# A change to a kernel

A Trainium2 kernel in raw Bass. Each change is traced through the code before it is run; then its result is given, and at the end why.

## The inputs

From the reference program:

~~~python
kernel_name = 'mk_recurrent_d2_jaxref_r8_4e01af'
~~~

The reference program's inputs, by name, type and shape:

~~~text
L0_attn_x: float32 [4, 1024, 128]
L0_attn_W_in: float32 [512, 128]
L0_attn_conv_w: float32 [256, 1, 4]
L0_attn_conv_b: float32 [256]
L0_attn_W_x: float32 [32, 256]
L0_attn_W_dt: float32 [256, 256]
L0_attn_b_dt: float32 [256]
L0_attn_A_log: float32 [16]
L0_attn_D_param: float32 [256]
L0_attn_W_out: float32 [128, 256]
L0_attn_ln_g: float32 [256]
L0_attn_ln_b: float32 [256]
L0_ffn_wg: float32 [128, 8]
L0_ffn_W: float32 [8, 128, 128]
L0_ffn_b: float32 [8, 128]
L1_attn_Wq: float32 [128, 128]
L1_attn_bq: float32 [128]
L1_attn_Wk: float32 [128, 128]
L1_attn_bk: float32 [128]
L1_attn_Wv: float32 [128, 128]
L1_attn_bv: float32 [128]
L1_attn_Wo: float32 [128, 128]
L1_attn_bo: float32 [128]
L1_ffn_gate_w: float32 [128, 8]
L1_ffn_w1: float32 [8, 128, 512]
L1_ffn_w2: float32 [8, 512, 128]
~~~

## The kernel

This version passes the check below. Parts that the changes do not touch are left out, as marked.

~~~python
from contextlib import ExitStack
import numpy as np
import concourse.bass as bass
from concourse import mybir
F32 = mybir.dt.float32
BF16 = mybir.dt.bfloat16
I32 = mybir.dt.int32
ALU = mybir.AluOpType
ACT = mybir.ActivationFunctionType
AX_X = mybir.AxisListType.X
P = 128
B, T, D = 4, 1024, 128
NBLK = T // P
HALF = T // 2
# ... lines 15 to 20 left out
H, HD = 16, 8
# ... lines 22 to 24 left out
PARTS = 96
LOWEST = float(np.finfo(np.float32).min)
ONE_BITS = 29
def mixed_layers(nc, t, out):
    with ExitStack() as ctx:
# ... lines 30 to 33 left out
        ps = ctx.enter_context(nc.psum_tensor("ps", [P, 8, HALF], F32))
        def banks(b, n, parts=P):
            return ps[0:parts, b:b + n, :].rearrange("p b c -> p (b c)")
# ... lines 37 to 41 left out
        ident = sb("ident", [P, P])
# ... lines 43 to 105 left out
        cos = sb("cos", [P, T])
        sin = sb("sin", [P, T])
        w_qk = sb("w_qk", [P, 4, P])
        b_qk = sb("b_qk", [P, 5])
        w_v = sb("w_v", [P, P])
        b_v = sb("b_v", [P, P])
        w_o = sb("w_o", [P, P])
        xT = sb("xT", [P, T])
        q_op = sb("q_op", [PARTS, H, T], BF16)
# ... lines 115 to 121 left out
        o_T = sb("o_T", [P, T])
        rsum = sb("rsum", [P, NBLK, HG])
        att = sb("att", [P, NBLK, P])
        attT = sb("attT", [P, T])
        s1T = sb("s1T", [P, T])
        w1 = [sb(f"w1_{i}", [P, HID]) for i in range(2)]
        w2 = [sb(f"w2_{i}", [P, HID // P, D]) for i in range(2)]
        acc_bf = sb("acc_bf", [P, T], BF16)
        silu_bf = sb("silu_bf", [P, T], BF16)
        gpad = sb("gpad", [P, NBLK, PARTS])
        gparts1 = sb("gparts1", [PARTS, T], BF16)
# ... lines 133 to 135 left out
        step = sb("step", [P, B, E], I32)
# ... lines 137 to 140 left out
        flat = [t_[:].rearrange("p h t -> p (h t)") for t_ in big]
        rot = [flat[0][:, j * T:(j + 1) * T] for j in range(2)]
        qk_parts = [f[:, n:n + 3 * T // 2].bitcast(BF16).rearrange("p (j t) -> p j t", j=3)
                    for f, n in ((flat[0], 2 * T), (flat[1], 0))]
        hid = [flat[1][:, 3 * HALF + j * HALF:3 * HALF + (j + 1) * HALF] for j in range(4)]
        weighted = flat[1][:, 7 * HALF:8 * HALF]
# ... lines 147 to 154 stand in the diff
        sems = {}
        def S(name):
            if name not in sems:
                sems[name] = sem(name)
            return sems[name]
        loads = [
            (ident[:], t["ident"]), (before_tok[:], t["before_tok"]), (pick[:], t["pick"]),
# ... lines 162 to 178 left out
        EXP_AHEAD = 5
# ... lines 180 to 184 left out
        def alone(engine):
            engine.sem_inc(S("passed"), 1)
        cols = [slice(c * HALF, (c + 1) * HALF) for c in range(2)]
        block = ctx.enter_context(nc.Block())
        @block.sync
        def _(sp):
            for b in range(B):
                sp.dma_start(x_all[:, b], t["x"][b].rearrange("(k p) d -> p k d", p=P)).then_inc(S("x_loaded"), 16)
            for dst, src in loads:
                sp.dma_start(dst, src).then_inc(S("w_loaded"), 16)
            sp.wait_ge(S("probs_ready"), 2)
            for dst, src in loads1:
                sp.dma_start(dst, src).then_inc(S("w1_loaded"), 16)
            def store_parts(b, i):
# ... lines 199 to 211 stand in the diff
                        part = parts_dram[i, (j // 3, j % 3)[i]].rearrange("(h d) t -> d h t", d=HD)
                        sp.dma_start(op[j * HD:(j + 1) * HD, hh], part[:, hh]).then_inc(S(f"ops_loaded{h0}"), 16)
                store_parts(b, 0)
                sp.wait_ge(S("parts_stored0"), 16 * b + 16)
                load_ops(q_op, 0, 0)
                store_parts(b, 1)
                sp.wait_ge(S("parts_stored1"), 16 * b + 16)
                load_ops(k_op, 1, 0)
                load_ops(q_op, 0, H // 2)
                load_ops(k_op, 1, H // 2)
                with sp.Fori(1, E // 2) as e2:
                    for i in range(2):
                        e = e2 * 2 + i
                        sp.wait_ge(S("hid_used"), 8 * (b * E + e) - 8 + HID_AHEAD)
                        sp.dma_start(w1[i][:], t["w1"][e]).then_inc(S(f"expert_loaded{i}"), 16)
                        sp.dma_start(w2[i][:], t["w2"][e].rearrange("(m p) d -> p m d", p=P)).then_inc(S(f"expert_loaded{i}"), 16)
                sp.wait_ge(S("top_parts_ready"), b + 1)
# ... lines 229 to 236 stand in the diff
            pool.wait_ge(S("w_loaded"), N_LOADS)
            for k in range(TAPS):
                i = nc.gpsimd.tensor_tensor(w_tap[:, k, :], w_in[:, 0:DI], tap_b[:, k, :], ALU.mult)
            i.then_inc(S("taps_ready"), 1)
            pool.sem_inc(S("hc_ready"), 2)
            def times_c(i, n):
# ... lines 243 to 245 left out
                nc.gpsimd.tensor_tensor(hc[i][:, 0, DVE_PART:], hs[i][:, 0, DVE_PART:], c_sb[i][:, DVE_PART:], ALU.mult)
                nc.gpsimd.tensor_tensor(hc[i][:, 1], hs[i][:, 1], c_sb[i][:], ALU.mult).then_inc(S("hc_ready"), 1)
            with pool.Fori(0, B) as b:
                for n, h in enumerate((1, 0)):
                    pool.wait_ge(S("u1_ready"), 2 * b + n + 1)
                    nc.gpsimd.tensor_tensor(hc[0][:, h], hs[1][:, h], dA[0][:, h], ALU.subtract).then_inc(S("lost_ready"), 1)
# ... lines 252 to 254 left out
            with pool.Fori(0, B) as b:
                pool.wait_ge(S("acc_zero"), b + 1)
                alone(pool)
                with pool.Fori(0, E) as e:
                    for c in range(2):
# ... lines 260 to 262 left out
                        nc.gpsimd.tensor_tensor(acc[:, cols[c]], acc[:, cols[c]], weighted, ALU.add).then_inc(S("acc_done"), 1)
        @block.scalar
        def _(act):
# ... lines 266 to 268 left out
            act.sem_inc(S("c_ready"), 1)
            act.wait_ge(S("setup"), 1)
            def norms(n):
                act.wait_ge(S("var_ready"), n + 1)
                A(std[:], mv[:, :, 1], ACT.Sqrt, bias=eps_col[:]).then_inc(S("std_ready"), 1)
                for b in range(B):
                    act.wait_ge(S("xnT_ps"), n * B + b + 1)
                    A(xnT_all[:, b, TAPS - 1:], banks(2 * (b % 3), 2), ACT.Copy).then_inc(S("xnT_ready"), 1)
# ... lines 277 to 282 left out
            def keep_c(i, n):
                act.wait_ge(S("c_ps"), n + 1)
                act.wait_ge(S("hc_ready"), n + 1)
                A(c_sb[i][:], banks(2, 2), ACT.Copy).then_inc(S("c_ready"), 1)
            def front(b):
                act.wait_ge(S("conv_ps"), 2 * b + 1)
                A(xc[:, 0, :], banks(0, 2), ACT.Silu, bias=conv_b[:, 0:1]).then_inc(S("xc_ready"), 1)
                act.wait_ge(S("gateT_ps"), b + 1)
                A(gateT[:], banks(6, 2, E), ACT.Copy)
                A(gparts[:], banks(6, 2, PARTS), ACT.Copy).then_inc(S("part1"), 1)
                act.wait_ge(S("conv_ps"), 2 * b + 2)
                A(xc[:, 1, :], banks(4, 2), ACT.Silu, bias=conv_b[:, 1:2]).then_inc(S("xc_ready"), 1)
                act.wait_ge(S("rest_ready"), 2 * b + 1)
                A(gparts[32:64, :], rest[32:64, :], ACT.Copy)
                A(mid[64:96, :], rest[64:96, :], ACT.Copy).then_inc(S("part2"), 1)
            def middle(b):
                for n, h in enumerate((1, 0)):
                    act.wait_ge(S("dt_ps"), 2 * b + 2)
                    if h == 0:
                        act.wait_ge(S("relu_ready"), 2 * b + 1)
                    A(dt_[:, h, :], banks(2 + 2 * h, 2), ACT.Abs, bias=b_dt[:, h:h + 1]).then_inc(S("abs_ready"), 1)
                for n, h in enumerate((1, 0)):
                    act.wait_ge(S("abs_ready"), 2 * b + n + 1)
                    A(dA[0][:, h], dt_[:, h], ACT.Exp, scale=-1.0).then_inc(S("u_ready"), 1)
                for n, h in enumerate((1, 0)):
                    act.wait_ge(S("u_ready"), 2 * b + n + 1)
                    A(dA[1][:, h], dA[0][:, h], ACT.Ln, bias=1.0).then_inc(S("ln_ready"), 1)
                act.wait_ge(S("bc_ps"), b + 1)
                A(bc[:], banks(0, 2, PARTS), ACT.Copy).then_inc(S("part1"), 1)
                for h in range(NH2):
                    i = A(skip[:, h, :], xc[:, h, :], ACT.Identity, scale=d_par[:, h:h + 1], bias=ln_b[:, h:h + 1])
                i.then_inc(S("skip_ready"), 1)
                act.wait_ge(S("rest_ready"), 2 * b + 2)
                A(bc[32:64, :], rest[32:64, :], ACT.Copy)
                A(mid[64:96, :], rest[64:96, :], ACT.Copy).then_inc(S("part2"), 1)
                act.wait_ge(S("dt_ready"), 2 * b + 2)
                for i in range(2):
                    decay(i, i, b * NS + i)
                act.wait_ge(S("ffn_done"), b * E + E + 2)
                A(s_gT[:], banks(6, 2), ACT.Silu).then_inc(S("s_g_ready"), 1)
                for i in range(2):
                    keep_c(i, b * NS + i)
                with act.Fori(1, NS // 2) as s2:
                    for i in range(2):
                        decay(i, s2 * 2 + i, b * NS + s2 * 2 + i)
                        keep_c(i, b * NS + s2 * 2 + i)
            def tail(b):
                act.wait_ge(S("summed"), b * NS + NS + 2)
                for c in range(2):
                    A(hs[0][:, :, cols[c]], y_ps(c), ACT.Copy).then_inc(S("y_ready"), 1)
                for c in range(2):
                    act.wait_ge(S("yc_ready"), 2 * b + c + 1)
                    A(dA[0][:, :, cols[c]], hs[1][:, :, cols[c]], ACT.Square).then_inc(S("sq_ready"), 1)
                for c in range(2):
                    act.wait_ge(S("yvar_ps"), 2 * b + c + 1)
                    A(c_sb[0][:, cols[c]], ps[:, 2 + c, :], ACT.Ln, bias=eps_col[:]).then_inc(S("lnvar"), 1)
                for c in range(2):
                    act.wait_ge(S("lnvar"), 2 * b + c + 1)
                    A(c_sb[1][:, cols[c]], c_sb[0][:, cols[c]], ACT.Exp, scale=-0.5).then_inc(S("yrstd_ready"), 1)
                for c in range(2):
                    act.wait_ge(S("z_ps"), 2 * b + c + 1)
                    A(zs[:, :, cols[c]], y_ps(c), ACT.Silu).then_inc(S("zs_ready"), 1)
            norms(0)
            front(0)
            with act.Fori(0, B - 1) as b:
                middle(b)
                tail(b)
                front(b + 1)
            middle(B - 1)
            tail(B - 1)
            norms(1)
            act.sem_inc(S("s_half"), HALF_AHEAD)
# ... lines 355 to 372 stand in the diff
                    act.wait_ge(S("top_done"), n - 3 + TOP_AHEAD)
                    A(half_sb[k % 4], ps[:, 3 + k % 2, :], ACT.Copy).then_inc(S("s_half"), 1)
                def expert(n, between):
                    for c in range(2):
                        act.wait_ge(S("gate1_ps"), 2 * n + c + 1)
                        act.wait_ge(S("acc_done"), 2 * n + c + 1)
                        A(gate_sb[c], ps[:, 5 + c, :], ACT.Copy).then_inc(S("gate_sb_ready"), 1)
                        between(c, 0)
                        for q in range(4):
                            u = 8 * n + 4 * c + q
                            act.wait_ge(S("hid_ps"), u + 1)
                            act.wait_ge(S("hid_used"), u - 3 + HID_AHEAD)
# ... lines 385 to 394 stand in the diff
                expert(b * E + 1, nothing)
                with act.Fori(1, E // 2 - 1) as e2:
                    for i in range(2):
                        def halves_between(c, step):
                            for u in ((), range(2), range(2, 6), range(6, 10), range(10, 16))[step]:
# ... lines 400 to 402 left out
                A(top_parts[:, 0, :], ps[:, 0, 0:P], ACT.Copy).then_inc(S("top_part1"), 1)
                act.wait_ge(S("top_rest_ready"), b + 1)
                A(top_parts[:, 1, :], top_rest[:], ACT.Copy).then_inc(S("top_part2"), 1)
                for e in (E - 2, E - 1):
                    expert(b * E + e, nothing)
                def exps(i, m):
                    act.wait_ge(S("pv_done"), m + 1)
                    for j in range(HG):
                        act.wait_ge(S("sT_ps"), m * HG + j + 1)
                        A(big[i][:, j, :], banks(2 * TILE[i * HG + j], 2), ACT.Exp, scale=HD ** -0.5).then_inc(S("exp_done"), 1)
                def keep_o(ng):
                    act.wait_ge(S("pv_done"), ng * 8 + 8 + 2)
                    A(o_T[:], banks(6, 2), ACT.Copy).then_inc(S("o_ready"), 1)
                def exp_group(g, first=False):
# ... lines 417 to 421 left out
                    with act.Fori(1, NBLK // 2) as k2:
                        for i in range(2):
                            exps(i, m0 + k2 * 2 + i)
                act.wait_ge(S("acc_done"), 2 * E * b + 2 * E + 2)
                exp_group(0, first=True)
# ... lines 427 to 439 stand in the diff
            V.memset(eps_col[:], EPS)
            V.memset(ones_bf[:], 1.0)
            V.memset(zeros_bf[:], 0.0)
# ... lines 443 to 446 left out
            V.tensor_scalar(a_neg[:], a_exp[:], -1.0, None, ALU.mult).then_inc(S("setup"), 1)
            dve.sem_inc(S("scanned"), 2)
            dve.sem_inc(S("b_used"), 1)
            dve.sem_inc(S("c_used"), 1)
            dve.sem_inc(S("parts_ready"), 1)
            dve.sem_inc(S("dt_seen"), 1)
            dve.sem_inc(S("x1_ready"), 1)
# ... lines 454 to 474 left out
            def router(n, result):
# ... lines 476 to 479 left out
                V.tensor_tensor(lg[:], logits, over(m8[:], 2, E), ALU.subtract).then_inc(S("lg_ready"), 1)
                dve.wait_ge(S("ex_ready"), n + 1)
                V.tensor_reduce(s8[:], ex[:], AX_X, ALU.add).then_inc(S("s8_ready"), 1)
# ... lines 483 to 485 left out
                V.tensor_tensor(result, ex[:], over(r8[:], 2, E), ALU.mult).then_inc(S("probs_ready"), 1)
                dve.wait_ge(S("probs_ready"), n + 1)
            def second_parts(parts, bank, n):
                dve.wait_ge(S("part1"), n + 1)
                dve.wait_ge(S("parts_ready"), n + 1)
                V.tensor_tensor(rest[:], banks(bank, 2, PARTS), parts[:], ALU.subtract).then_inc(S("rest_ready"), 1)
            def third_parts(parts, n):
                dve.wait_ge(S("rest_ready"), n + 1)
                dve.wait_ge(S("part2"), n + 1)
                V.tensor_tensor(parts[64:96, :], rest[64:96, :], mid[64:96, :], ALU.subtract).then_inc(S("parts_ready"), 1)
            def times_c(i, n):
# ... lines 497 to 499 left out
                V.tensor_tensor(hc[i][:, 0, 0:DVE_PART], hs[i][:, 0, 0:DVE_PART], banks(2, 2)[:, 0:DVE_PART],
                                ALU.mult).then_inc(S("c_used"), 1)
            def scan_step(i, n, first=False):
# ... lines 503 to 505 left out
                V.tensor_tensor(hs[i][:], xc[:], over(banks(0, 2), 1, NH2), ALU.mult).then_inc(S("b_used"), 1)
# ... lines 507 to 511 left out
                V.tensor_tensor_scan(h, dA[i][:].rearrange("p h t -> p (h t)"), h, 0.0,
                                     ALU.mult, ALU.add).then_inc(S("scanned"), 1)
# ... lines 514 to 520 left out
            V.tensor_tensor(eqw[:], eqw[:], over(rank_w[:], 1, B * NBLK), ALU.mult).then_inc(S("eqw_ready"), 1)
# ... lines 522 to 528 left out
            V.scalar_tensor_tensor(kept[:], ps[:, 7, 0:B * NBLK * E].rearrange("p (k e) -> p k e", e=E), float(CAP0),
                                   choice[:], ALU.is_lt, ALU.mult).then_inc(S("kept_ready"), 1)
# ... lines 531 to 533 left out
            def front(b):
                for g in range(3):
                    i = V.tensor_scalar(gate0[:, :, 32 * g:32 * g + E], gates0[:, b], 1.0, None, ALU.mult)
                i.then_inc(S("gate0_ready"), 1)
            def middle(b):
                def expert_in(*experts):
                    for e in experts:
                        dve.wait_ge(S("gate_ps"), b * E + e + 1)
                        dve.wait_ge(S("ffn_done"), b * E + e + 1)
                        V.tensor_tensor(xg[e % 2][:], xnT_all[:, b, TAPS - 1:], banks(2 + 2 * (e % 2), 2),
                                        ALU.mult).then_inc(S("xg_ready"), 1)
                dve.wait_ge(S("dt_ps"), 2 * b + 1)
                for h in range(NH2):
                    if h == 1:
                        dve.wait_ge(S("abs_ready"), 2 * b + 1)
                    V.tensor_scalar(hs[0][:, h, :], banks(2 + 2 * h, 2), b_dt[:, h:h + 1], 0.0, ALU.add,
                                    ALU.max).then_inc(S("relu_ready"), 1)
                for n, h in enumerate((1, 0)):
                    dve.wait_ge(S("u_ready"), 2 * b + n + 1)
                    V.tensor_scalar(hs[1][:, h], dA[0][:, h], 1.0, -1.0, ALU.add, ALU.add).then_inc(S("u1_ready"), 1)
                expert_in(0, 1)
                for n, h in enumerate((1, 0)):
                    dve.wait_ge(S("ln_ready"), 2 * b + n + 1)
                    V.tensor_tensor(hs[0][:, h], hs[0][:, h], dA[1][:, h], ALU.add).then_inc(S("relu_ln_ready"), 1)
                second_parts(bc, 0, 2 * b + 1)
                expert_in(2)
                for n, h in enumerate((1, 0)):
                    dve.wait_ge(S("lost_ready"), 2 * b + n + 1)
                    dve.wait_ge(S("relu_ln_ready"), 2 * b + n + 1)
                    V.tensor_tensor(dt_[:, h], hs[0][:, h], hc[0][:, h], ALU.subtract).then_inc(S("dt_ready"), 1)
                    expert_in(3 + n)
                for i in range(2):
                    V.memset(dA[i][:, :, 0:1], 0.0)
                dve.wait_ge(S("dt_ready"), 2 * b + 2)
                dve.wait_ge(S("skip_ready"), b + 1)
                V.tensor_tensor(xc[:], dt_[:], xc[:], ALU.mult).then_inc(S("dtx_ready"), 1)
                expert_in(5)
                third_parts(bc, 2 * b + 1)
                expert_in(6, 7)
                scan_step(0, b * NS, first=True)
                scan_step(1, b * NS + 1)
                with dve.Fori(1, NS // 2) as s2:
                    for i in range(2):
                        scan_step(i, b * NS + s2 * 2 + i)
                times_c(1, b * NS + NS - 1)
            def tail(b, more):
                if more:
                    front(b + 1)
                for c in range(2):
                    dve.wait_ge(S("ymean_ps"), 2 * b + c + 1)
                    V.tensor_tensor(hs[1][:, :, cols[c]], hs[0][:, :, cols[c]], over(ps[:, c, :], 1, NH2),
                                    ALU.subtract).then_inc(S("yc_ready"), 1)
                for c in range(2):
                    dve.wait_ge(S("yc_ready"), 2 * b + c + 1)
                    dve.wait_ge(S("yrstd_ready"), 2 * b + c + 1)
                    V.tensor_tensor(hc[0][:, :, cols[c]], hs[1][:, :, cols[c]], over(c_sb[1][:, cols[c]], 1, NH2),
                                    ALU.mult).then_inc(S("yn_ready"), 1)
                for c in range(2):
                    dve.wait_ge(S("yn_ready"), 2 * b + c + 1)
                    for h in range(NH2):
                        i = V.scalar_tensor_tensor(hc[1][:, h, cols[c]], hc[0][:, h, cols[c]], ln_g[:, h:h + 1],
                                                   skip[:, h, cols[c]], ALU.mult, ALU.add)
                    i.then_inc(S("yd_ready"), 1)
                for c in range(2):
                    dve.wait_ge(S("yd_ready"), 2 * b + c + 1)
                    dve.wait_ge(S("zs_ready"), 2 * b + c + 1)
                    V.tensor_tensor(hc[0][:, :, cols[c]], hc[1][:, :, cols[c]], zs[:, :, cols[c]], ALU.mult).then_inc(S("mix_ready"), 1)
                if more:
                    second_parts(gparts, 6, 2 * b + 2)
                for c in range(2):
                    dve.wait_ge(S("s0_ps"), 2 * b + c + 1)
                    V.tensor_tensor(c_sb[0][:, cols[c]], s_gT[:, cols[c]], ps[:, 2 + c, :], ALU.mult).then_inc(S("sg_ready"), 1)
                for c in range(2):
                    dve.wait_ge(S("sgT_ps"), 2 * b + c + 1)
                    x_half = x_all[:, b, c * NBLK // 2:(c + 1) * NBLK // 2].rearrange("p k d -> p (k d)")
                    V.tensor_tensor(x_half, x_half, ps[:, c, :], ALU.add).then_inc(S("x1_ready"), 1)
                if more:
                    third_parts(gparts, 2 * b + 2)
# ... lines 612 to 614 left out
            with dve.Fori(0, B - 1) as b:
                middle(b)
                tail(b, True)
            middle(B - 1)
            tail(B - 1, False)
# ... lines 620 to 623 left out
            V.memset(bit[:], 1 << ONE_BITS)
            V.memset(gpad[:], 0.0)
            V.memset(v_grp[:], 0.0).then_inc(S("setup1"), 1)
# ... lines 627 to 632 stand in the diff
            dve.sem_inc(S("thr_step"), 1)
            def by_block(ap):
                return over(ap, 2, NBLK)
            with dve.Fori(0, ONE_BITS + 1) as i:
# ... lines 637 to 641 left out
                V.scalar_tensor_tensor(step[:], ps[:, 0, 0:B * E].rearrange("p (b e) -> p b e", e=E), float(K1), bit[:],
                                       ALU.is_ge, ALU.mult).then_inc(S("step_ready"), 1)
                dve.wait_ge(S("step_ready"), i + 1)
                V.tensor_scalar(bit[:], bit[:], 1, None, ALU.logical_shift_right)
                V.tensor_tensor(thr[:], thr[:], step[:], ALU.bitwise_or).then_inc(S("thr_step"), 1)
# ... lines 647 to 650 left out
            V.tensor_scalar(need[:], ps[:, 0, 0:B * E].rearrange("p (b e) -> p b e", e=E), -1.0, float(K1),
                            ALU.mult, ALU.add).then_inc(S("need_ready"), 1)
# ... lines 653 to 656 left out
            V.tensor_tensor(picked[:], picked[:], at_thr[:], ALU.mult).then_inc(S("need_ready"), 1)
            dve.wait_ge(S("need_ready"), 3)
            V.tensor_tensor(picked[:], picked[:], over_thr[:], ALU.add).then_inc(S("need_ready"), 1)
            dve.wait_ge(S("need_ready"), 4)
# ... lines 661 to 692 stand in the diff
                        n = (b * H + h0 + odd) * NBLK + k
                        dve.wait_ge(S("s_near_ps"), n + 1)
                        dve.wait_ge(S("s_half"), n + 1 + HALF_AHEAD)
# ... lines 696 to 699 left out
                        if k % 2:
                            dve.wait_ge(S("top_done"), n + 1 + TOP_AHEAD)
                            V.tensor_scalar(top[:, bass.ds((h0 + odd) * NBLK + k - 1, 2)], top_run[k // 2 % 2][:, :, HALF - 1],
                                            1.0, None, ALU.mult).then_inc(S("top_out"), 1)
                def weigh(n, c):
                    dve.wait_ge(S("gate_sb_ready"), 2 * n + c + 2)
# ... lines 706 to 723 stand in the diff
                weigh(b * E, 1)
                for c in range(2):
                    weigh(b * E + 1, c)
                with dve.Fori(1, E // 2 - 1) as e2:
# ... lines 728 to 733 left out
                V.tensor_tensor(top_rest[:], ps[:, 0, 0:P], top_parts[:, 0, :], ALU.subtract).then_inc(S("top_rest_ready"), 1)
                dve.wait_ge(S("top_rest_ready"), b + 1)
                dve.wait_ge(S("top_part2"), b + 1)
                V.tensor_tensor(top_parts[:, 2, :], top_rest[:], top_parts[:, 1, :], ALU.subtract).then_inc(S("top_parts_ready"), 1)
# ... lines 738 to 741 left out
                def group_v(g):
                    dve.wait_ge(S("pv_done"), (b * 4 + g) * 8 + 2)
                    V.tensor_scalar(v_grp[:, :, :, 0:HD],
                                    v_tok[:, :, bass.ds(g * HG * HD, HG * HD)].rearrange("p k (j d) -> p k j d", j=HG),
                                    1.0, None, ALU.mult).then_inc(S("v_grp_ready"), 1)
                def divide(g):
                    ng = b * 4 + g
                    dve.wait_ge(S("o_ps"), ng + 1)
                    o = banks(6, 2).rearrange("p (k j c) -> p k j c", k=NBLK, j=HG)
                    V.reciprocal(rsum[:], o[:, :, :, HD]).then_inc(S("rsum_ready"), 1)
                    dve.wait_ge(S("rsum_ready"), ng + 1)
                    V.tensor_tensor(att[:, :, bass.ds(g * HG * HD, HG * HD)].rearrange("p k (j d) -> p k j d", j=HG),
                                    o[:, :, :, 0:HD], over(rsum[:], 3, HD), ALU.mult).then_inc(S("att_ready"), 1)
                group_v(0)
# ... lines 756 to 768 stand in the diff
            pe.wait_ge(S("w_loaded"), N_LOADS)
            pe.wait_ge(S("setup"), 1)
            pe.sem_inc(S("summed"), 2)
            pe.sem_inc(S("ffn_done"), 2)
            def turn(src, bank):
                for k in range(NBLK):
                    i = nc.tensor.transpose(ps[:, bank + k // 4, (k % 4) * P:(k % 4 + 1) * P], src(k), ident[:])
                return i
            def norms(n, wg):
# ... lines 778 to 784 left out
                for b in range(B):
# ... lines 786 to 788 left out
                    turn(lambda k: xn[b % 2][:, k, :], 2 * (b % 3)).then_inc(S("xnT_ps"), 1)
# ... lines 790 to 828 left out
            def middle(b):
# ... lines 830 to 890 left out
            def tail(b, more):
                over_channels(b, hs[0], 0, "y_ready", "ymean_ps")
                z_path(b)
                over_channels(b, dA[0], 2, "sq_ready", "yvar_ps")
                if more:
                    pe.wait_ge(S("yc_ready"), 2 * b + 2)
                    conv(b + 1, 0, 0)
                    conv(b + 1, 0, 1)
                    pe.wait_ge(S("zs_ready"), 2 * b + 2)
                    gates(b + 1)
                    conv(b + 1, 1, 0)
                for c in range(2):
                    pe.wait_ge(S("mix_ready"), 2 * b + c + 1)
                    for k in range(NH2):
                        i = M(ps[:, 2 + c, :], w_out[:, k, :], hc[0][:, k, cols[c]], start=(k == 0), stop=(k == NH2 - 1))
                    i.then_inc(S("s0_ps"), 1)
                if more:
                    conv(b + 1, 1, 1)
                    pe.wait_ge(S("xc_ready"), 2 * b + 3)
                for c in range(2):
                    pe.wait_ge(S("sg_ready"), 2 * b + c + 1)
                    for k in range(NBLK // 2):
                        kk = c * NBLK // 2 + k
                        i = nc.tensor.transpose(ps[:, c, k * P:(k + 1) * P], c_sb[0][:, kk * P:(kk + 1) * P], ident[:])
                    i.then_inc(S("sgT_ps"), 1)
# ... lines 916 to 945 left out
            M(ranks, before_tok[:], at_thr[:], start=True, stop=False, skip_group_check=True)
            for k in range(1, NBLK):
                i = M(ranks[:, :, k:, :], ones_bf[:], at_thr[:, :, 0:NBLK - k, :], start=False, stop=(k == NBLK - 1),
# ... lines 949 to 951 left out
            pe.wait_ge(S("setup1"), 2)
            pe.wait_ge(S("need_ready"), 5)
# ... lines 954 to 970 stand in the diff
                    k = v % NBLK
                    for c, bank, done in ((1, 3 + v % 2, "s_far_ps"), (0, v % 3, "s_near_ps")):
# ... lines 973 to 976 left out
                        M(ps[:, bank, :], q_op[:, h + v // NBLK, k * P:(k + 1) * P], k_op[:, h + v // NBLK, cols[c]],
                          start=True, stop=True).then_inc(S(done), 1)
                def expert(e, i, between):
                    n = b * E + e
                    pe.wait_ge(S(f"expert_loaded{i}"), b * 128 + (e - i) * 16 + 32)
                    for c in range(2):
                        pe.wait_ge(S("hid_ready"), 8 * n + 4 * c + 1)
                        M(ps[:, 5 + c, :], pick[:, e, :], gparts1[:, cols[c]], start=True, stop=True).then_inc(S("gate1_ps"), 1)
# ... lines 985 to 991 left out
                        def down(q):
# ... lines 993 to 995 left out
                            M(ps[:, 7, :], w2[i][:, q, :], hid[q], start=(q == 0), stop=(q == 3)).then_inc(S("hid_used"), 1)
                        for step, (product, q) in enumerate(((up, 0), (up, 1), (down, 0), (up, 2), (down, 1), (up, 3),
                                                             (down, 2), (down, 3))):
                            product(q)
                            between(c, step)
# ... lines 1001 to 1009 stand in the diff
                            m = M(ps[:, k // 4, (k % 4) * P:(k % 4 + 1) * P], xT[:, k * P:(k + 1) * P], w_v[:],
                                  start=True, stop=True)
# ... lines 1012 to 1020 stand in the diff
                pe.wait_ge(S("v_ready"), b + 1)
                alone(pe)
                with pe.Fori(1, E // 2 - 1) as e2:
                    pe.wait_ge(S(f"ops_loaded{H // 2}"), 16 * 18 * (b + e2 - 1) + 1)
                    for i in range(2):
                        def scores_between(c, step):
                            for u in range(2):
                                score(e2 * 8 - 8, i * 32 + c * 16 + step * 2 + u)
                        expert(e2 * 2 + i, i, scores_between)
                pe.wait_ge(S("top_out"), (b + 1) * P // 2 + 2)
                nc.tensor.transpose(ps[:, 0, 0:P], top[:], ident[:]).then_inc(S("top_ps"), 1)
# ... lines 1032 to 1034 left out
                def scores(g, k):
                    i = k % 2
                    for j in range(HG):
                        n = ((b * 4 + g) * 8 + k) * HG + j
                        pe.wait_ge(S("exp_done"), n + 1 - LAG[i * HG + j] + EXP_AHEAD)
# ... lines 1040 to 1043 left out
                def sum_values(g, k):
                    pe.wait_ge(S("exp_done"), ((b * 4 + g) * 8 + k) * HG + HG + EXP_AHEAD)
# ... lines 1046 to 1049 left out
                    m.then_inc(S("pv_done"), 1)
                def turn_o(g):
                    pe.wait_ge(S("o_ready"), b * 4 + g + 1)
                    turn(lambda k: o_T[:, k * P:(k + 1) * P], 6).then_inc(S("o_ps"), 1)
                    pe.wait_ge(S("att_ready"), b * 4 + g + 1)
                def score_group(g, first=False):
# ... lines 1056 to 1059 left out
                    if not first:
                        turn_o(g - 1)
                    pe.wait_ge(S("v_grp_ready"), b * 4 + g + 1)
                    for c in range(2):
                        M(ps[:, 6 + c, :], zeros_bf[:, 0:P], zeros_bf[:], start=True, stop=False, skip_group_check=True)
                    sum_values(g, 0)
                    for k in range(2, NBLK):
                        scores(g, k)
                        sum_values(g, k - 1)
                score_group(0, first=True)
# ... lines 1070 to 1084 stand in the diff
    angle = np.tile(np.concatenate([angle, angle]), (H, 1)).astype(np.float32)
    sign = np.where(np.arange(P) % 2 == 0, -1.0, 1.0).astype(np.float32)[:, None]
    return {"cos": np.cos(angle), "sin": sign * np.sin(angle)}
def host_constants():
    i = np.arange(P)
    bf = mybir.dt.np(BF16)
    pick = np.zeros((PARTS, 2 * NS, P), np.float32)
# ... lines 1092 to 1144 left out
~~~

## The check

Each version is built for the chip and then run in the instruction-level simulator with its race detector on. The run must end, and the outputs must be finite and agree with the reference within bounds. A version can fail by a data race, a semaphore race, a deadlock, NaN or inf, wrong values, a read of memory that it has not written, or a refusal by the build. The simulator fills memory that was never written with NaN and refuses most reads of bytes that still belong to an earlier tile.

## Change 1, to the kernel above

~~~diff
--- before.py
+++ after.py
@@ -147,8 +147,8 @@
         top_run = [flat[0][:, j * T:(j + 1) * T].rearrange("p (k t) -> p k t", k=2) for j in range(2)]
         half_sb = [flat[0][:, 2 * T + j * HALF:2 * T + (j + 1) * HALF] for j in range(4)]
         gate_sb = [o_T[:, j * HALF:(j + 1) * HALF] for j in range(2)]
-        grest = s1T[0:PARTS, :]
-        gmid = att[0:PARTS].rearrange("p k c -> p (k c)").bitcast(BF16)[:, 0:T]
+        grest = flat[1][0:PARTS, 3 * HALF:5 * HALF]
+        gmid = acc_bf[0:PARTS]
         acc = attT
         parts_dram = nc.dram_tensor("parts_dram", (2, 3, P, T), BF16, kind="Internal").ap()
         top_dram = nc.dram_tensor("top_dram", (3, H * NBLK, P), BF16, kind="Internal").ap()
@@ -199,13 +199,14 @@
                 sp.wait_ge(S("qk_parts_ready"), 2 * b + i + 1)
                 sp.dma_start(parts_dram[i].rearrange("j p t -> p j t"), qk_parts[i]).then_inc(S(f"parts_stored{i}"), 16)
             sp.sem_inc(S(f"ops_loaded{H // 2}"), 1)
-            with sp.Fori(0, B) as b:
-                sp.wait_ge(S("pv_done"), b * 32 + 2)
-                sp.dma_start(q_op[72:75], t["q_tail"][0:3]).then_inc(S("ops_loaded0"), 16)
+            def first_weights(b):
                 for e in range(2):
                     sp.wait_ge(S("hid_used"), 8 * (b * E + e) - 8 + HID_AHEAD)
                     sp.dma_start(w1[e][:], t["w1"][e]).then_inc(S(f"expert_loaded{e}"), 16)
                     sp.dma_start(w2[e][:], t["w2"][e].rearrange("(m p) d -> p m d", p=P)).then_inc(S(f"expert_loaded{e}"), 16)
+            def sequence(b, more):
+                sp.wait_ge(S("pv_done"), b * 32 + 2)
+                sp.dma_start(q_op[72:75], t["q_tail"][0:3]).then_inc(S("ops_loaded0"), 16)
                 def load_ops(op, i, h0):
                     hh = slice(h0, h0 + H // 2)
                     for j in range(9):
@@ -229,8 +230,14 @@
                 sp.dma_start(top_dram.rearrange("j r q -> r j q"), top_parts[:]).then_inc(S("top_stored"), 16)
                 sp.wait_ge(S("top_stored"), 16 * b + 16)
                 sp.dma_start(q_op[72:75], top_dram.rearrange("j (h k) q -> j h (k q)", h=H)).then_inc(S("top_loaded"), 16)
-                sp.wait_ge(S("out_ready"), b + 1)
+                if more:
+                    first_weights(b + 1)
+                sp.wait_ge(S("out_ready"), b + 2)
                 sp.dma_start(out[b].rearrange("(k p) d -> p k d", p=P), x_all[:, b]).then_inc(S("stored"), 16)
+            first_weights(0)
+            with sp.Fori(0, B - 1) as b:
+                sequence(b, True)
+            sequence(B - 1, False)
             sp.wait_ge(S("stored"), 16 * B)
         @block.gpsimd
         def _(pool):
@@ -355,18 +362,20 @@
             act.sem_inc(S("hid_ready"), 2)
             act.sem_inc(S("gate_sb_ready"), 1)
             act.wait_ge(S("w1_loaded"), N_LOADS1)
-            with act.Fori(0, B) as b:
+            def first_gates(b):
                 act.wait_ge(S("gpadT_ps"), b + 1)
-                A(gparts1[:], banks(5, 2, PARTS), ACT.Copy).then_inc(S("gpart1"), 1)
+                A(gparts1[:], banks(4, 2, PARTS), ACT.Copy).then_inc(S("gpart1"), 1)
+            def second_gates(b):
                 act.wait_ge(S("grest_ready"), b + 1)
                 A(gparts1[32:64, :], grest[32:64, :], ACT.Copy)
                 A(gmid[64:96, :], grest[64:96, :], ACT.Copy).then_inc(S("gpart2"), 1)
-                def first_part(i):
-                    act.wait_ge(S("rot_ready"), 2 * b + i + 1)
-                    A(qk_parts[i][:, 0, :], rot[0], ACT.Copy).then_inc(S("qk_part1"), 1)
-                def second_part(i):
-                    act.wait_ge(S("qk_rest"), 2 * b + i + 1)
-                    A(qk_parts[i][:, 1, :], rot[1], ACT.Copy).then_inc(S("qk_part2"), 1)
+            def first_part(b, i):
+                act.wait_ge(S("rot_ready"), 2 * b + i + 1)
+                A(qk_parts[i][:, 0, :], rot[0], ACT.Copy).then_inc(S("qk_part1"), 1)
+            def second_part(b, i):
+                act.wait_ge(S("qk_rest"), 2 * b + i + 1)
+                A(qk_parts[i][:, 1, :], rot[1], ACT.Copy).then_inc(S("qk_part2"), 1)
+            def middle(b):
                 def half_out(h, k):
                     n = (b * H + h) * NBLK + k
                     act.wait_ge(S("s_far_ps"), n + 1)
@@ -385,10 +394,10 @@
                             A(hid[q], ps[:, 5 + (c + 1 + q) % 2, :], ACT.Gelu_apprx_tanh).then_inc(S("hid_ready"), 1)
                             between(c, q + 1)
                 def qk_between(c, step):
-                    if step == 0:
-                        first_part(c)
-                    if step == 1:
-                        second_part(c)
+                    if c == 0 and step == 1:
+                        first_part(b, 1)
+                    if c == 0 and step == 3:
+                        second_part(b, 1)
                 def nothing(c, step):
                     pass
                 expert(b * E, qk_between)
@@ -427,13 +436,31 @@
                 with act.Fori(1, H // HG) as g:
                     exp_group(g)
                 keep_o(b * 4 + 3)
+            def tail(b, more):
+                if more:
+                    first_gates(b + 1)
                 A(acc_bf[:], acc[:], ACT.Copy).then_inc(S("acc_bf_ready"), 1)
                 act.wait_ge(S("acc_bf_ready"), b + 1)
                 A(silu_bf[:], acc_bf[:], ACT.Silu).then_inc(S("silu_ready"), 1)
                 act.wait_ge(S("attT_ps"), b + 1)
-                A(attT[:], banks(0, 2), ACT.Copy).then_inc(S("attT_ready"), 1)
+                A(attT[:], banks(6, 2), ACT.Copy).then_inc(S("attT_ready"), 1)
+                if more:
+                    act.wait_ge(S("silu_ready"), b + 1)
+                    second_gates(b + 1)
+                    first_part(b + 1, 0)
                 act.wait_ge(S("s1_ps"), b + 1)
-                A(s1T[:], banks(2, 2), ACT.Identity, bias=b_qk[:, 4:5]).then_inc(S("s1_ready"), 1)
+                A(s1T[:], banks(4, 2), ACT.Identity, bias=b_qk[:, 4:5]).then_inc(S("s1_ready"), 1)
+                if more:
+                    second_part(b + 1, 0)
+            first_gates(0)
+            second_gates(0)
+            first_part(0, 0)
+            second_part(0, 0)
+            with act.Fori(0, B - 1) as b:
+                middle(b)
+                tail(b, True)
+            middle(B - 1)
+            tail(B - 1, False)
         @block.vector
         def _(dve):
             V = nc.vector
@@ -627,6 +654,7 @@
             dve.wait_ge(S("setup1"), 1)
             V.memset(v_grp[:, :, :, HD:HD + 1], 1.0).then_inc(S("setup1"), 1)
             dve.sem_inc(S("top_done"), TOP_AHEAD)
+            dve.sem_inc(S("out_ready"), 1)
             dve.sem_inc(S("weighted_ready"), 1)
             dve.sem_inc(S("top_out"), 2)
             dve.sem_inc(S("acc_done"), 2)
@@ -661,32 +689,38 @@
             V.tensor_tensor(gate1[:], picked[:], probs[:], ALU.mult).then_inc(S("need_ready"), 1)
             dve.wait_ge(S("need_ready"), 5)
             dve.wait_ge(S("w1_loaded"), N_LOADS1)
-            with dve.Fori(0, B) as b:
+            def front(b):
                 V.tensor_scalar(xT[:], xnT_all[:, b, TAPS - 1:], 1.0, None, ALU.mult).then_inc(S("xT_ready"), 1)
                 for i in range(3):
                     j = V.tensor_scalar(gpad[:, :, 32 * i:32 * i + E], gate1[:, b], 1.0, None, ALU.mult)
                 j.then_inc(S("gpad_ready"), 1)
+            def rest_gates(b):
+                dve.wait_ge(S("gpart1"), b + 1)
+                V.tensor_tensor(grest, banks(4, 2, PARTS), gparts1[:], ALU.subtract).then_inc(S("grest_ready"), 1)
+            def third_gates(b):
+                dve.wait_ge(S("grest_ready"), b + 1)
+                dve.wait_ge(S("gpart2"), b + 1)
+                V.tensor_tensor(gparts1[64:96, :], grest[64:96, :], gmid[64:96, :], ALU.subtract).then_inc(S("gparts1_ready"), 1)
+            def rotary(b, i):
+                if i == 1:
+                    dve.wait_ge(S("qk_parts_ready"), 2 * b + 1)
+                dve.wait_ge(S("qk_ps"), 2 * b + i + 1)
+                V.scalar_tensor_tensor(rot[0], banks(0, 2), b_qk[:, 2 * i:2 * i + 1], cos[:], ALU.add, ALU.mult)
+                V.scalar_tensor_tensor(rot[1], banks(2, 2), b_qk[:, 2 * i + 1:2 * i + 2], sin[:],
+                                       ALU.add, ALU.mult).then_inc(S("halves_ready"), 1)
+            def rotary_sum(b, i):
+                dve.wait_ge(S("halves_ready"), 2 * b + i + 1)
+                V.tensor_tensor(rot[0], rot[0], rot[1], ALU.add).then_inc(S("rot_ready"), 1)
+            def remainder(b, i):
+                dve.wait_ge(S("rot_ready"), 2 * b + i + 1)
+                dve.wait_ge(S("qk_part1"), 2 * b + i + 1)
+                V.tensor_tensor(rot[1], rot[0], qk_parts[i][:, 0, :], ALU.subtract).then_inc(S("qk_rest"), 1)
+            def third_part(b, i):
+                dve.wait_ge(S("qk_rest"), 2 * b + i + 1)
+                dve.wait_ge(S("qk_part2"), 2 * b + i + 1)
+                V.tensor_tensor(qk_parts[i][:, 2, :], rot[1], qk_parts[i][:, 1, :], ALU.subtract).then_inc(S("qk_parts_ready"), 1)
+            def middle(b):
                 V.memset(acc[:], 0.0).then_inc(S("acc_zero"), 1)
-                dve.wait_ge(S("gpart1"), b + 1)
-                V.tensor_tensor(grest, banks(5, 2, PARTS), gparts1[:], ALU.subtract).then_inc(S("grest_ready"), 1)
-                def rotary(i):
-                    if i == 1:
-                        dve.wait_ge(S("qk_parts_ready"), 2 * b + 1)
-                    dve.wait_ge(S("qk_ps"), 2 * b + i + 1)
-                    V.scalar_tensor_tensor(rot[0], banks(0, 2), b_qk[:, 2 * i:2 * i + 1], cos[:], ALU.add, ALU.mult)
-                    V.scalar_tensor_tensor(rot[1], banks(2, 2), b_qk[:, 2 * i + 1:2 * i + 2], sin[:],
-                                           ALU.add, ALU.mult).then_inc(S("halves_ready"), 1)
-                def rotary_sum(i):
-                    dve.wait_ge(S("halves_ready"), 2 * b + i + 1)
-                    V.tensor_tensor(rot[0], rot[0], rot[1], ALU.add).then_inc(S("rot_ready"), 1)
-                def remainder(i):
-                    dve.wait_ge(S("rot_ready"), 2 * b + i + 1)
-                    dve.wait_ge(S("qk_part1"), 2 * b + i + 1)
-                    V.tensor_tensor(rot[1], rot[0], qk_parts[i][:, 0, :], ALU.subtract).then_inc(S("qk_rest"), 1)
-                def third_part(i):
-                    dve.wait_ge(S("qk_rest"), 2 * b + i + 1)
-                    dve.wait_ge(S("qk_part2"), 2 * b + i + 1)
-                    V.tensor_tensor(qk_parts[i][:, 2, :], rot[1], qk_parts[i][:, 1, :], ALU.subtract).then_inc(S("qk_parts_ready"), 1)
                 def head_tops(h):
                     odd, h0 = h
                     for k in range(NBLK):
@@ -706,18 +740,11 @@
                     dve.wait_ge(S("hid_used"), 8 * n + 4 * c + 4 + HID_AHEAD)
                     dve.wait_ge(S("acc_done"), 2 * n + c + 2)
                     V.tensor_tensor(weighted, ps[:, 7, :], gate_sb[c], ALU.mult).then_inc(S("weighted_ready"), 1)
-                rotary(0)
-                dve.wait_ge(S("grest_ready"), b + 1)
-                dve.wait_ge(S("gpart2"), b + 1)
-                V.tensor_tensor(gparts1[64:96, :], grest[64:96, :], gmid[64:96, :], ALU.subtract).then_inc(S("gparts1_ready"), 1)
-                rotary_sum(0)
-                remainder(0)
-                third_part(0)
-                rotary(1)
-                rotary_sum(1)
+                rotary(b, 1)
+                rotary_sum(b, 1)
+                remainder(b, 1)
                 weigh(b * E, 0)
-                remainder(1)
-                third_part(1)
+                third_part(b, 1)
                 dve.wait_ge(S("v_ps"), b + 1)
                 V.tensor_tensor(v_tok[:], banks(0, 2).rearrange("p (k c) -> p k c", k=NBLK), over(b_v[:], 1, NBLK),
                                 ALU.add).then_inc(S("v_ready"), 1)
@@ -756,13 +783,36 @@
                 with dve.Fori(1, H // HG) as g:
                     group_v(g)
                     divide(g - 1)
+                return divide
+            def tail(b, more, divide):
+                if more:
+                    front(b + 1)
                 divide(3)
+                if more:
+                    rest_gates(b + 1)
+                    rotary(b + 1, 0)
+                    third_gates(b + 1)
+                    rotary_sum(b + 1, 0)
                 dve.wait_ge(S("silu_ready"), b + 1)
                 dve.wait_ge(S("s1_ready"), b + 1)
                 V.tensor_tensor(o_T[:], s1T[:], silu_bf[:], ALU.mult).then_inc(S("sg1_ready"), 1)
+                if more:
+                    remainder(b + 1, 0)
                 dve.wait_ge(S("sg1_ps"), b + 1)
                 xb = x_all[:, b].rearrange("p k d -> p (k d)")
-                V.tensor_tensor(xb, xb, banks(0, 2), ALU.add).then_inc(S("out_ready"), 1)
+                V.tensor_tensor(xb, xb, banks(6, 2), ALU.add).then_inc(S("out_ready"), 1)
+                if more:
+                    third_part(b + 1, 0)
+            front(0)
+            rest_gates(0)
+            rotary(0, 0)
+            third_gates(0)
+            rotary_sum(0, 0)
+            remainder(0, 0)
+            third_part(0, 0)
+            with dve.Fori(0, B - 1) as b:
+                tail(b, True, middle(b))
+            tail(B - 1, False, middle(B - 1))
         @block.tensor
         def _(pe):
             M = nc.tensor.matmul
@@ -954,17 +1004,21 @@
             pe.sem_inc(S("pv_done"), 2)
             pe.sem_inc(S("exp_done"), EXP_AHEAD)
             pe.sem_inc(S("hid_used"), HID_AHEAD)
-            with pe.Fori(0, B) as b:
+            def project(b, i, j):
+                for c in range(2):
+                    m = M(ps[:, 2 * j + c, :], w_qk[:, 2 * i + j, :], xT[:, cols[c]], start=True, stop=True)
+                if j == 1:
+                    m.then_inc(S("qk_ps"), 1)
+            def front_gates(b):
                 pe.wait_ge(S("gpad_ready"), b + 1)
                 for k in range(NBLK):
-                    m = nc.tensor.transpose(ps[0:PARTS, 5 + k // 4, (k % 4) * P:(k % 4 + 1) * P], gpad[:, k, :], ident[:])
+                    m = nc.tensor.transpose(ps[0:PARTS, 4 + k // 4, (k % 4) * P:(k % 4 + 1) * P], gpad[:, k, :], ident[:])
                 m.then_inc(S("gpadT_ps"), 1)
+            def front_q(b):
                 pe.wait_ge(S("xT_ready"), b + 1)
-                def project(i, j):
-                    for c in range(2):
-                        m = M(ps[:, 2 * j + c, :], w_qk[:, 2 * i + j, :], xT[:, cols[c]], start=True, stop=True)
-                    if j == 1:
-                        m.then_inc(S("qk_ps"), 1)
+                for j in range(2):
+                    project(b, 0, j)
+            def middle(b):
                 def score(h, v):
                     n = (b * H + h) * NBLK + v
                     lag = 1 if v == 0 else 3
@@ -1001,9 +1055,9 @@
                 def projections_between(c, step):
                     if c == 0 and step == 1:
                         pe.wait_ge(S("halves_ready"), 2 * b + 1)
-                        project(1, 0)
+                        project(b, 1, 0)
                     if c == 0 and step == 2:
-                        project(1, 1)
+                        project(b, 1, 1)
                     if c == 1 and step == 0:
                         pe.wait_ge(S("halves_ready"), 2 * b + 2)
                         for k in range(NBLK):
@@ -1012,9 +1066,8 @@
                         m.then_inc(S("v_ps"), 1)
                 def nothing(c, step):
                     pass
-                for j in range(2):
-                    project(0, j)
                 pe.wait_ge(S("gparts1_ready"), b + 1)
+                pe.wait_ge(S("out_ready"), b + 1)
                 expert(0, 0, projections_between)
                 expert(1, 1, nothing)
                 pe.wait_ge(S("ops_loaded0"), 16 * 19 * (b + 1))
@@ -1070,15 +1123,27 @@
                 with pe.Fori(1, H // HG) as g:
                     score_group(g)
                 sum_values(H // HG - 1, NBLK - 1)
+                return turn_o
+            def tail(b, more, turn_o):
+                if more:
+                    front_gates(b + 1)
                 turn_o(H // HG - 1)
-                pe.wait_ge(S("exp_done"), (b + 1) * P + EXP_AHEAD)
-                turn(lambda k: att[:, k, :], 0).then_inc(S("attT_ps"), 1)
+                if more:
+                    front_q(b + 1)
+                turn(lambda k: att[:, k, :], 6).then_inc(S("attT_ps"), 1)
                 pe.wait_ge(S("attT_ready"), b + 1)
-                for c in range(2):
-                    m = M(ps[:, 2 + c, :], w_o[:], attT[:, cols[c]], start=True, stop=True)
+                if more:
+                    pe.wait_ge(S("grest_ready"), b + 2)
+                for c in range(2):
+                    m = M(ps[:, 4 + c, :], w_o[:], attT[:, cols[c]], start=True, stop=True)
                 m.then_inc(S("s1_ps"), 1)
                 pe.wait_ge(S("sg1_ready"), b + 1)
-                turn(lambda k: o_T[:, k * P:(k + 1) * P], 0).then_inc(S("sg1_ps"), 1)
+                turn(lambda k: o_T[:, k * P:(k + 1) * P], 6).then_inc(S("sg1_ps"), 1)
+            front_gates(0)
+            front_q(0)
+            with pe.Fori(0, B - 1) as b:
+                tail(b, True, middle(b))
+            tail(B - 1, False, middle(B - 1))
 def rotary_tables():
     inv = (np.float32(1.0) / np.float32(10000.0) ** (np.arange(0, HD, 2, dtype=np.float32) / np.float32(HD)))
     angle = np.arange(T, dtype=np.float32)[None, :] * inv[:, None].astype(np.float32)
~~~

### Trace

1. Hunks in order.
 - `grest` moves to `flat[1][0:96, 3*HALF:5*HALF]`; `gmid` moves to `acc_bf[0:96]`.
 - SP: `first_weights` is split out and run for b+1 before the `out` store; the `out_ready` wait becomes b+2.
 - ScalarE: the gate parts read banks 4,5 (was 5,6) and split into `first_gates`/`second_gates`. q parts of b+1 move into `tail(b)`, k parts go to `qk_between` steps 1 and 3 of c=0, `attT` reads banks 6,7, `s1T` reads banks 4,5.
 - VectorE: `out_ready` gains an initial 1; the prologue and q rotary of b+1 move into the tail; `third_part(b, 1)` comes after `weigh(b*E, 0)`; the output adds banks 6,7.
 - TensorE: `front_gates`/`front_q` of b+1 run in the tail, the `exp_done` wait goes, waits on `grest_ready` and `out_ready` come, and the banks move to 4,5 and 6,7.

2. `grest` columns. HALF=512, so `grest` is columns 1536..2560 of `flat[1]`. `qk_parts[1]` is columns 0..1536, `hid[0]` and `hid[1]` are exactly 1536..2560, and `weighted` is 3584..4096. Could `rest_gates(b+1)` overwrite `big[1]` while the value matmuls read it? On VectorE it follows `divide(3)`, which waits `o_ps`; `turn_o` precedes that with `o_ready`, and `keep_o` waits the last `pv_done`. Those reads are over. Could ScalarE's Gelu write `hid[0]` while `third_gates` reads `grest`? The first hidden product follows TensorE's wait on `gparts1_ready`, which that read's instruction increments. Closed.

3. `gmid` on `acc_bf`. In the tail `acc_bf` is written, then Silu reads it, then `act.wait_ge(S("silu_ready"), b + 1)` precedes `second_gates(b + 1)`. The next write of `acc_bf`, a whole sequence later, lies behind `gparts1_ready` through TensorE's `gate1_ps`. The operand is BF16 [96, T], rows 64:96 being written before `third_gates` reads them behind `gpart2`. No unwritten row is read.

4. Does dropping `exp_done` expose banks 0 to 5? The last `sum_values(3, 7)` waits ((b*4+3)*8+7)*4+4+EXP_AHEAD = 128(b+1)+EXP_AHEAD, the removed value exactly. `front_gates(b+1)` on banks 4,5 and `front_q(b+1)` on banks 0..3 come after it on the same queue. The removed wait was a duplicate.

5. Banks 4,5 in the tail: transposes write them, ScalarE `first_gates` reads (`gpart1`), VectorE `rest_gates` reads behind `gpart1` (`grest_ready`), and TensorE writes `w_o` products behind `pe.wait_ge(S("grest_ready"), b + 2)`. ScalarE reads them into `s1T` behind `s1_ps`. Before expert 0 writes bank 5, TensorE has passed `sg1_ready`, which VectorE gives only after `s1_ready`. Each handover has a wait; this matters because the Trainium skill's PSUM page says even two engines' reads of one bank collide.

6. Banks 6,7: `keep_o` reads, `o_ready`, `turn_o` writes, VectorE `divide(3)` reads, `att_ready` ends `turn_o`, att transposes write, ScalarE copies (`attT_ready`), sg1 transposes write, VectorE adds and increments `out_ready`. Expert 0 of the next sequence writes 6 and 7. With the initial 1, `out_ready` is 1 at b=0, 2 after tail 0, 4 after tail 2; `pe.wait_ge(S("out_ready"), b + 1)` therefore needs 1, 2, 3, 4. SP needs 2, 3, 4, 5, and the last is reached after tail 3. Both increments come from VectorE in sequence. The counts agree.

7. Can the tail deadlock? With b=0: VectorE `front(1)` gives `gpad_ready` 2 and `xT_ready` 2. TensorE transposes gates; ScalarE, after `keep_o`, copies them. TensorE `turn_o` lets VectorE finish `divide(3)`, then `rest_gates(1)` gives `grest_ready` 2. TensorE `front_q(1)` gives `qk_ps` 3, and att transposes give `attT_ps` 1. ScalarE copies `attT`, does `second_gates(1)`, and waits `rot_ready` 3; VectorE reaches it through rotary, `third_gates` (`gpart2` 2) and the sum, none needing `s1_ready`. ScalarE then takes `s1_ps`; VectorE multiplies, does `remainder(1,0)`, and ScalarE's `second_part` gets `qk_rest` 3. `third_part` follows `sg1_ps`. No cycle.

8. Expert 0 of the middle: ScalarE stops after Gelu q=0 on `rot_ready` 2b+2. Does TensorE reach `project(b,1,1)` without another Gelu? Its order is up 0, up 1, `project(b,1,0)`, down 0, `project(b,1,1)`; down 0 uses hid 0, already made, and up 1 uses bank 5, already copied as gate. So `qk_ps` 2b+2 arrives. VectorE then does rotary, sum and `remainder` before `weigh`, so ScalarE's step 3 wait on `qk_rest` is met before Gelu q=3, which `weigh`'s four downs need. The v product waits `halves_ready` 2b+2, already given. Closed.

9. Early writes of other buffers. `front(b+1)` writes `xT`: VectorE passed `v_ps` of b, behind all projections, and the `hid_used` wait of the last `weigh`, behind all up products. It writes `gpad`: the old transposes finished before `gpart1`. `rot` and `qk_parts[0]` in `flat[0]` come after the attention reads as in step 2, and stored parts of b finished before its `ops_loaded` waits. `acc` is `attT`: `memset(acc)` in the next middle follows VectorE's `s1_ready` wait, so the `w_o` reads are done. `o_T` as `gate_sb` is rewritten behind `gate1_ps`, issued after the sg1 transposes; the skill's TensorE page states matmuls complete in program order.

10. Weights. E=8 from `b * 128`. `first_weights(1)` waits 8*8-8=56 and 64 plus HID_AHEAD: expert 6 frees slot 0 at 56, expert 7 frees slot 1 at 64. These come before attention, so SP does not stall on the tail, and increments to `expert_loaded0/1` keep their order. SP then holds at `out_ready`, but the next experts 0 and 1 need nothing else from it.

11. Startup: `front_gates(0)` writes bank 4 where the passing code wrote 5 and 6. Bank 4's last printed user is the xnT pair 4,5, copied by one ScalarE instruction, while `need_ready` 5 stands ahead. Lines between are left out, a small remainder of doubt, as is the allocation of `big`.

12. The riskiest new access is the tail's reuse of banks 4,5 while the next gates are still read; `grest_ready` at b+2 closes it. No printed line leaves an access unordered or a wait unmet, so the forecast is a pass.

Verdict before the run: it passes the check (chance of passing: 86 in 100).

### Result

The version passed the check.

## Why change 1 passed

A near version deadlocked:

~~~text
DeadlockException: Deadlock detected!
simulate(): machine quiescent with 16 timeline(s) still parked — deadlock:
  Core 0: DVE waits for PE, PE waits for ACT, ACT waits for DVE.
  The program has branches, so an instruction said to be still to come may never run.
  Core 0: DVE is stuck at I-3338 (EventSemaphore, just before kernel.py:742): hid_used (Sem105) is 19 and must be >= 20. PE I-6239 (Matmult, kernel.py:1050) adds 1 on each pass of its loop, and PE is stuck in that loop at I-6257; 95 more instructions would add to it.
[cut]
~~~

From that version to this one:

~~~diff
--- before.py
+++ after.py
@@ -743,6 +743,6 @@
                 rotary(b, 1)
                 rotary_sum(b, 1)
+                remainder(b, 1)
                 weigh(b * E, 0)
-                remainder(b, 1)
                 third_part(b, 1)
                 dve.wait_ge(S("v_ps"), b + 1)
~~~

A place easily broken is the first half of expert `b * E`, where ScalarE interleaves the key split with the Gelus. In `qk_between`, step 3 of c=0 calls `second_part(b, 1)`, which waits `qk_rest` at 2b+2 and stands before the Gelu of q=3. VectorE gives that count in `remainder(b, 1)`. `weigh(b * E, 0)` needs `hid_used` at `8 * n + 4 * c + 4 + HID_AHEAD`, all four down products, and the fourth reads `hid[3]` from that Gelu.

So `remainder(b, 1)` must precede `weigh(b * E, 0)` on VectorE, as this version has it. `third_part(b, 1)` may follow: ScalarE waits for nothing of it in that half.

The near version put `weigh` first. Its message shows DVE waiting for PE, PE for ACT and ACT for DVE, with `hid_used` 19 of 20: one increment short. That fits three downs done and the fourth waiting. By the hunk headers line 742 is the multiply in `weigh`, so the stuck wait is its `hid_used` wait; the message does not name the call, and by the code it is the first one, `weigh(b * E, 0)` at b=0. The printed part of the message does not name the ScalarE wait; by the code it is the one on `qk_rest`.

The rule comes from the code: each engine's block is taken in order, so a wait cannot be met by an instruction behind it in a cycle. In the kernel before the change `weigh(b * E, 0)` also preceded `remainder(1)`. There `second_part` ran at step 1 of each c, the key's at c=1, after all the Gelus of c=0.

On a chip. No chip run of this version is shown, and a pass in the simulator leaves that open.

The trace in hindsight. The forecast was right. Step 8 decided it: it ran the first expert's order on three engines and found that `remainder` stands before `weigh`, so `qk_rest` comes before the Gelu of q=3. The near run's 19 of 20 is consistent with that chain. Step 11 rested on left-out lines: who used bank 4 before `front_gates(0)`, and the allocation of `big`; the pass settles both for the simulator only. The tail's reuse of banks 4 and 5, which step 12 called the riskiest, is held by `pe.wait_ge(S("grest_ready"), b + 2)`; no run shows it without that wait (not run).

To carry over. When work is moved between steps of an interleaved loop on one engine, run the other engines' orders against the new place: each count it now waits for must be given before any instruction that needs that loop's later results.
